# A change to a kernel

A Trainium2 kernel in raw Bass. Each change is traced through the code before it is run; then its result is given, and at the end why.

## The inputs

From the reference program:

~~~python
kernel_name = 'mk_gnn_preln_d4_gnn_r8_1c03f0'
~~~

The reference program's inputs, by name, type and shape:

~~~text
x: float32 [12500, 64]
src: int32 [200000]
dst: int32 [200000]
edge_attr_32: float32 [200000, 32]
edge_type_16: int32 [200000]
L0_gnn_weight: float32 [16, 64, 64]
L0_gnn_h_bias: float32 [64]
L0_gnn_loop_weight: float32 [64, 64]
L1_gnn_W: float32 [64, 128]
L1_gnn_b: float32 [64]
L2_gnn_W1: float32 [160, 128]
L2_gnn_b1: float32 [128]
L2_gnn_W2: float32 [128, 64]
L2_gnn_b2: float32 [64]
L2_gnn_Wn: float32 [64, 64]
L2_gnn_bn: float32 [64]
L3_gnn_u: float32 [256, 64]
L3_gnn_W1: float32 [96, 128]
L3_gnn_b1: float32 [128]
L3_gnn_W2: float32 [192, 64]
L3_gnn_b2: float32 [64]
~~~

## The kernel

This version passes the check below. Parts that the changes do not touch are left out, as marked.

~~~python
from contextlib import ExitStack
import concourse.bass as bass
from concourse import mybir
F32 = mybir.dt.float32
BF16 = mybir.dt.bfloat16
I32 = mybir.dt.int32
ALU = mybir.AluOpType
ACT = mybir.ActivationFunctionType
AX = mybir.AxisListType
DVE_ENGINE = mybir.EngineType.DVE
SP_ENGINE = mybir.EngineType.SP
ACT_ENGINE = mybir.EngineType.Activation
PE_ENGINE = mybir.EngineType.PE
P = 128
D = 64
FE = 32
H = 128
RELS = 16
DEG = D + FE
N = 12500
E = 200000
KW = 7
BLK = P * KW
NB = -(-N // BLK)
# ... lines 25 to 27 left out
TILES = 4
GE = P * TILES
PER = 8
SLOTS = 4
ITERS = -(-E // (GE * PER))
G = ITERS * PER
CH = -(-G // P)
# ... lines 35 to 38 left out
F8 = mybir.dt.float8e4
# ... lines 40 to 58 left out
DENSE_1 = 312
DENSE_EDGES = DENSE_1 * GE
DENSE_CH = -(-DENSE_1 // P)
HI = NPAD // P
PIECES, PIECE = 4, 25
CUTS = 2
HALF_ROWS = 50
UNIT_COLS = 10
WIDEST = 7
STRIP_COLS = 128
HOT_END = HI * WIDEST
HOT_W = HOT_END + (2 * HALF_ROWS - HI) * WIDEST
# ... lines 71 to 73 left out
TABLE_ROWS = DENSE_EDGES // ROW_STEP + SPARE_ROWS
PACKED = (TABLE_ROWS - 1) * ROW_STEP + P
# ... lines 76 to 81 stand in the diff
    for cols, shapes in PANEL_STRIPS:
        panels.append((cols, len(shapes), node, at))
        for shape in shapes:
# ... lines 85 to 98 left out
PANELS, STRIPS, FRAMES, RUNS, DENSE_NODES, COUNT_TILES, TABLE = lay_out()
def make_units():
    units, ends = [], []
    for strip, (_, _, begin, end) in enumerate(STRIPS):
# ... lines 103 to 110 left out
UNITS, STRIP_UNITS = make_units()
TILE_WIDTH = [width for width, tiles, _, _ in FRAMES for _ in range(tiles)]
UNIT_TILES = [held[-1][3] + held[-1][1] for _, held in UNITS]
QUADS = -(-COUNT_TILES // TILES)
LIST_CH = -(-COUNT_TILES // P)
CHECKED = STRIP_UNITS[0]
SEQUENCE = list(range(len(PANELS)))[::-1]
SPANS = ((29, 8), (72, 16), (116, 24), (164, 32), (201, 40), (242, 48), (290, 56), (335, 64), (380, 72), (384, 80),
         (G, P))
# ... lines 120 to 122 left out
def gnn_program(nc, x, src, dst, edge_attr, edge_type, w_rel, b_rel, w_loop, w_sum, b_sum,
# ... lines 124 to 131 left out
    counts = nc.dram_tensor("counts", [TABLE], F8).ap()
    packed = nc.dram_tensor("packed", [PACKED], I32).ap()
    list_table = nc.dram_tensor("list_table", [TABLE_ROWS, P], I32).ap()
    with ExitStack() as ctx:
        def sb(name, shape, dt=F32, scope=ctx):
            return scope.enter_context(nc.sbuf_tensor(name, shape, dt))
        held = []
        def sem(name):
            held.append(nc.alloc_semaphore(name=name))
            return held[-1]
# ... lines 142 to 146 left out
        acc = sb("acc", [P, ACC_W])
        rel_dst = sb("rel_dst", [P, (G + PER) * TILES])
        idx_src = sb("idx_src", [P, (G + PER) * TILES], I32)
# ... lines 150 to 153 left out
        control = [{n: sb(f"{n}{t}", [1, w], I32) for n, w in (("last", 1), ("last_block", 1), ("outs", 1), ("runs", 1),
                                                              ("first", 1), ("first_block", 1),
                                                              ("schedule", NB + 1))} for t in range(2)]
# ... lines 157 to 163 left out
        ident = sb("ident", [P, P])
# ... lines 165 to 174 left out
        layer0 = ExitStack()
        idx_rel = sb("idx_rel", [P, (G + PER) * TILES], I32, layer0)
        low_key = sb("low_key", [P, LIST_CH * P], BF16, layer0)
        frame_key = sb("frame_key", [P, LIST_CH * P], F32, layer0)
        count_iota = sb("count_iota", [P, HI * WIDEST], F16, layer0)
# ... lines 180 to 187 stand in the diff
            end_phase()
            first_nodes(nc, sem, xs, w0_parts, rel_table, ident, locals())
            end_phase()
        env = locals()
# ... lines 192 to 195 left out
        for layer in range(4):
# ... lines 197 to 201 left out
def setup(nc, sem, env):
    x, src, dst, edge_type = env["x"], env["src"], env["dst"], env["edge_type"]
    xs, ident, iota, ident_bf = env["xs"], env["ident"], env["iota"], env["ident_bf"]
# ... lines 205 to 207 left out
    w_edge, acc, base_row, passes = env["w_edge"], env["acc"], env["base_row"], env["passes"]
# ... lines 209 to 218 left out
    lists_ready = sem("setup_lists_ready")
# ... lines 220 to 229 left out
    with ExitStack() as scope:
        def sb(name, shape, dt=F32):
            return scope.enter_context(nc.sbuf_tensor(name, shape, dt))
# ... lines 233 to 243 stand in the diff
        all_in = sb("all_in", [P, 1])
        low_end, high_end = ACC_W - DENSE_CH * GE - 3 * LIST_CH * P, ACC_W - DENSE_CH * GE
        packed_i = acc[:, high_end:ACC_W].bitcast(I32).rearrange("p (c e) -> p c e", c=DENSE_CH)
# ... lines 247 to 250 left out
        group_of = sb("group_of", [P, CH])
        span = sb("span", [P, CH])
        lowest = sb("lowest", [P, CH])
# ... lines 254 to 263 left out
        row_ps = scope.enter_context(nc.psum_tensor("row_ps", [P, 512], F32))
# ... lines 265 to 272 left out
        idx_src, idx_rel, rel_dst = env["idx_src"], env["idx_rel"], env["rel_dst"]
        count_iota, control, ordered, masked = (env["count_iota"], env["control"], env["ordered"],
                                                env["masked"])
        list_cols = env["list_cols"]
        packed, list_table = env["packed"], env["list_table"]
# ... lines 278 to 285 stand in the diff
                nc.gpsimd.memset(raw_dst[:, CH - 1, :], int(PAD_DST)).then_inc(zeroed, 1)
                nc.gpsimd.memset(raw_src[:, CH - 1, :], 0).then_inc(zeroed, 1)
                nc.gpsimd.memset(raw_typ[:, CH - 1, :], 0).then_inc(zeroed, 1)
# ... lines 289 to 298 left out
                nc.gpsimd.iota(iteration[:, :].rearrange("b (i g) -> b i g", g=PER), [[1, ITERS], [0, PER]],
                               base=1, channel_multiplier=0,
# ... lines 301 to 385 left out
            def _(dve):
                done = [0]
                def link(ins):
                    done[0] += 1
                    ins.then_inc(chain, 1)
                    dve.wait_ge(chain, done[0])
# ... lines 392 to 423 left out
                link(nc.vector.tensor_copy(first_wide[:, :, :],
                                           first[:, 0:DENSE_CH].unsqueeze(2).to_broadcast([P, DENSE_CH, P])))
                dve.sem_inc(firsts_ready, 1)
# ... lines 427 to 433 stand in the diff
                link(nc.vector.tensor_tensor(inside[:, :, :], off_f[:, :, :], spread(span), ALU.is_lt))
                link(nc.vector.scalar_tensor_tensor(out=inside[:, :, :], in0=off_f[:, :, :], scalar=0.0,
# ... lines 436 to 441 stand in the diff
                link(nc.vector.tensor_scalar(all_in[:, :], sum_ps[:, 0:1], float(E), None, ALU.is_equal))
                link(nc.vector.scalar_tensor_tensor(out=fast[:, :], in0=sum_ps[:, 1:2], scalar=0.0,
                                                    in1=all_in[:, :], op0=ALU.is_equal, op1=ALU.mult))
# ... lines 445 to 449 left out
                link(nc.vector.tensor_scalar(base_f[:, :], first[:, :], fast[:, 0:1], None, ALU.mult))
                link(nc.vector.tensor_copy(base_wide[:, :, :],
# ... lines 452 to 457 stand in the diff
                                                    in1=w0_parts[:, 0, :], op0=ALU.mult, op1=ALU.subtract))
                link(nc.vector.tensor_copy(w0_parts[:, 1, :], w0[:, :]))
                nc.vector.tensor_tensor(w0_parts[:, 2, :], w0[:, :], w0_parts[:, 1, :], ALU.subtract)
# ... lines 461 to 465 left out
                link(nc.vector.tensor_copy(first_row[:, :], search_ps[:, 0:DENSE_1]))
                dve.wait_ge(turned, len(lists) + 1)
# ... lines 468 to 473 stand in the diff
                nc.vector.tensor_reduce(ready[:, :], iteration[:, :], AX.X, ALU.max).then_inc(ready_made, 1)
                dve.wait_ge(turned, len(lists) + 3)
# ... lines 476 to 480 left out
                dve.wait_ge(turned, len(lists) + 4)
# ... lines 482 to 485 left out
            def _(pe):
# ... lines 487 to 496 left out
                for n, (to, laid, c) in enumerate(lists):
                    if n >= 4:
                        pe.wait_ge(evacuated, n - 3)
                    if c == 0:
# ... lines 501 to 512 stand in the diff
                    last.then_inc(turned, 1)
                turn_rows()
                for c in range(CH):
# ... lines 516 to 519 left out
                for half in range(2):
                    nc.tensor.transpose(w_ps[0:D, half * D:(half + 1) * D],
                                        w_sum_raw[:, half * D:(half + 1) * D],
                                        ident[0:D, 0:D]).then_inc(turned, 1)
# ... lines 524 to 527 left out
            def _(act):
                act.wait_ge(edges_loaded, 9 * 16)
# ... lines 530 to 540 stand in the diff
                            bias=float(-P) if to is rel_dst else 0.0)
                    nc.scalar.copy(
                        to[:, c * GE:c * GE + groups * TILES].rearrange("p (g u) -> p u g", u=TILES),
                        turned_lists[:, :, 0:groups]).then_inc(evacuated, 1)
# ... lines 545 to 548 left out
    link(nc.vector.tensor_copy(control["last"][:, :], last_f[0:1, :]))
# ... lines 550 to 553 left out
    link(nc.vector.tensor_scalar(control["first"][:, :], ordered[0:1, :], float(ITERS - 1), None, ALU.mult))
# ... lines 555 to 557 left out
def first_nodes(nc, sem, xs, w0_parts, table, ident, env):
    step = sem("first_step")
# ... lines 560 to 564 left out
    high_ready = sem("first_high_ready")
# ... lines 566 to 572 left out
    groups_found = sem("first_groups_found")
    places_found = sem("first_places_found")
    acc, dst, list_table = env["acc"], env["dst"], env["list_table"]
    list_cols, list_group, frame_key = env["list_cols"], env["list_group"], env["frame_key"]
    first_row = env["first_row"]
    table_stored, lists_in = env["table_stored"], env["lists_in"]
# ... lines 579 to 587 stand in the diff
        def sb(n, shape, dt=F32):
            return scope.enter_context(nc.sbuf_tensor("first_" + n, shape, dt))
        def ps(n, shape):
            return scope.enter_context(nc.psum_tensor("first_" + n, shape, F32))
        mean = sb("mean", [P, KW])
        rstd = sb("rstd", [P, KW])
        xc = sb("xc", [P, KW, D])
# ... lines 595 to 597 left out
        rows = [sb(f"rows{k}", [P, RELS * D]) for k in range(KW)]
        group_i = sb("group_i", [P, LIST_CH], I32)
        below = acc[:, 0:LIST_CH * DENSE_1].rearrange("p (c g) -> p c g", c=LIST_CH)
        place_f = sb("place_f", [P, LIST_CH])
        place_i = sb("place_i", [P, LIST_CH], I32)
        group_rows = acc[:, 0:LIST_CH * GE].bitcast(I32).rearrange("p (c e) -> p c e", c=LIST_CH)
# ... lines 604 to 606 left out
        row_ps = [ps(f"row_ps{i}", [P, 1024]) for i in range(2)]
        with nc.Block() as block:
# ... lines 609 to 647 left out
            def _(act):
# ... lines 649 to 657 left out
                def copy_rows(b, s, more):
                    for k in range(KW):
# ... lines 660 to 666 left out
                        nc.scalar.copy(rows[k][:, :], row_ps[slot][:, :]).then_inc(rows_copied, 1)
# ... lines 668 to 672 left out
                copy_rows(NB - 2, 0, True)
                copy_rows(NB - 1, 1, False)
# ... lines 675 to 704 stand in the diff
                dve.sem_inc(low_ready, 1)
                def linker(at):
                    done = [0]
                    def link(ins):
                        done[0] += 1
                        ins.then_inc(step, 1)
                        dve.wait_ge(step, at + done[0])
                    return link
                def normalise(b, s, at):
                    xb = xs[:, bass.ds(b, 1), :].rearrange("p a (k f) -> p (a k) f", k=KW)
# ... lines 715 to 786 left out
            def _(sp):
                to = table.rearrange("(b k p r) f -> b k p (r f)", p=P, k=KW, r=RELS)
                for k in range(KW):
                    sp.sem_inc(stored[k], 16)
                with sp.Fori(0, NB) as b:
                    for k in range(KW):
                        sp.wait_ge(rows_copied, b * KW + k + 3)
                        sp.dma_start(to[bass.ds(b, 1), k].rearrange("a p f -> (a p) f"),
                                     rows[k][:, :]).then_inc(stored[k], 16)
                for k in range(KW):
                    sp.wait_ge(stored[k], 16 * NB + 16)
# ... lines 798 to 804 stand in the diff
def layer_phase(nc, sem, layer, env):
    name = f"layer{layer}_"
    mlp = layer == 2
    final = layer == 3
    dense = layer in (1, 3)
    build = layer == 0
    nxt = layer + 1
    paired = nxt in (1, 3)
    acc = env["acc"]
# ... lines 814 to 818 left out
    ident, ident_bf, iota = env["ident"], env["ident_bf"], env["iota"]
    xs, rel_dst, edge_attr, out = env["xs"], env["rel_dst"], env["edge_attr"], env["out"]
    counts, keep = env["counts"], env["keep"]
    list_cols, lists_in = env["list_cols"], env["lists_in"]
    low_key, frame_key, count_iota = env["low_key"], env["frame_key"], env["count_iota"]
    control = env["control"][0 if layer == 0 else 1]
# ... lines 825 to 831 stand in the diff
    PARTS = 11
    PART_STEPS = (((0,), (), (1, 2, 3, 4), (), (5, 6), (7, 8), (9, 10)) if dense else
# ... lines 834 to 836 left out
    first_step = {}
    for b in range(NB - 1):
        if not dense:
            first_step[b] = BLOCK_ENDS[b] - FIRST * PER
        else:
            ready = 0
            for k, n in enumerate(SEQUENCE):
                cols, held, node, _ = PANELS[n]
# ... lines 845 to 865 left out
    acc_added = sem(name + "acc_added")
    cleared = sem(name + "cleared")
    shifted = sem(name + "shifted")
    if layer in (0, 2):
# ... lines 870 to 879 left out
    if build:
        ones_ready = sem(name + "ones_ready")
# ... lines 882 to 888 left out
        evacuated = sem(name + "evacuated")
        counts_stored = [sem(name + f"counts_stored{j}") for j in range(2)]
# ... lines 891 to 896 stand in the diff
        piece_done = sem(name + "piece_done")
        low_copied = sem(name + "low_copied")
# ... lines 899 to 927 left out
    with ExitStack() as scope:
        def sb(n, shape, dt=F32):
            return scope.enter_context(nc.sbuf_tensor(name + n, shape, dt))
        def ps(n, shape=(P, 512), dt=F32):
            return scope.enter_context(nc.psum_tensor(name + n, list(shape), dt))
        if mlp:
# ... lines 934 to 940 stand in the diff
            sum_ps = [ps(f"sum_ps{i}") for i in range(2)]
            window_iota = ps("window_iota")[:, 0:P]
# ... lines 943 to 950 left out
        else:
            sum_ps = [ps(f"sum_ps{i}") for i in range(2)]
            window_iota = ps("window_iota")[:, 0:P]
        stage_rows = {0: D, 1: DEG + 1, 2: H, 3: DEG + 1}[layer]
        stage = sb("stage", [P, BLK])
        mean = sb("mean", [P, KW])
        rstd = sb("rstd", [P, KW])
        if not final:
            xc = sb("xc", [P, KW, D])
# ... lines 960 to 964 left out
        rows = sb("rows", [P, KW, D + 2 * H]) if nxt == 2 else None
        zero_rows = sb("zero_rows", [P, H]) if nxt == 2 else None
        post_ps = ps("post_ps")
        own_ps = post_ps
        ht_ps = ps("ht_ps") if mlp else post_ps
        row_ps = [ps(f"row_ps{i}")[:, 0:D + 2 * H] for i in range(2)] if nxt == 2 else None
        out_w = D + 1 if nxt == 2 else D
        stores = 1 if final else 2
        steps = {0: 9, 1: 12, 2: 10, 3: 1}[layer]
        halves = [range(0, 4), range(4, KW)]
        out_blocks = out[0:(NB - 1) * BLK, :].rearrange("(b k p) f -> b p k f", p=P, k=KW)
# ... lines 976 to 983 stand in the diff
            cover = sb("cover", [P, -(-LIST_CH // TILES)])
            ones = sb("ones", [P, P])
            last_f = sb("last_f", [P, 1])
            unit_ps = [ps(f"unit_ps{i}", (P, 1024)) for i in range(2)]
            cert_ps, cover_ps = unit_ps[0][:, 0:1], unit_ps[0][:, 1:2]
# ... lines 989 to 996 stand in the diff
            units_before, u, spent = [0], 0, 0
            for q in range(NG):
                share_by = min(max(q + 1 - BEGIN, 0), END - BEGIN)
# ... lines 1000 to 1011 left out
        if dense:
            RING = 3
# ... lines 1014 to 1060 left out
        with nc.Block() as block:
# ... lines 1062 to 1091 left out
            def _(sp):
# ... lines 1093 to 1147 left out
                def load_piece(s):
# ... lines 1149 to 1151 left out
                    of = counts[at:at + held * P * HI * cols].rearrange("(s p w) -> p s w", s=held, p=P)
# ... lines 1153 to 1156 left out
                def load_pairs(s):
                    of = slice(-(-s * PIECE // KW), min(-(-(s + 1) * PIECE // KW), NB))
# ... lines 1159 to 1163 left out
                        if s < RING:
                            load_piece(s)
# ... lines 1166 to 1175 stand in the diff
                            load_attr(NIT, first, q + SLOTS - NG, None)
                        for k in stored_at.get(q, []):
# ... lines 1178 to 1219 left out
                sp.sem_inc(branch_begun, 1)
            @block.scalar
            def _(act):
                if mlp:
                    act.sem_inc(flip_ready, 1)
                act.sem_inc(stored, 16 * stores)
                if layer == 0:
                    act.sem_inc(attr_ready, SLOTS)
# ... lines 1228 to 1233 stand in the diff
                    act.sem_inc(rows_copied, 2)
                def place_attr(n, g):
                    j = g % SLOTS
                    act.wait_ge(attr_in[g], n * 16 + 16)
# ... lines 1238 to 1243 stand in the diff
                    nc.scalar.copy(attr_t[g % 2][:, :], attr_ps)
                    nc.scalar.copy(sel_t[g % 2][:, :], sel_ps).then_inc(flip_ready, 1)
# ... lines 1246 to 1248 left out
                def relu(n, g):
                    act.wait_ge(pre_added, n * PER + g + DONE)
                    nc.scalar.activation(msg[g][:, :, :], msg[g][:, :, :], ACT.Relu).then_inc(relu_ready, 1)
                def take_keys(m):
                    of = CHUNKS[m]
                    at = slice(of[0] * P, (of[-1] + 1) * P)
                    act.wait_ge(keys_turned, 2 * m + 1)
                    nc.scalar.activation(low_key[:, at], unit_ps[m % 2][:, 0:len(of) * P], ACT.Copy,
                                         bias=-1.0).then_inc(keys_out, 1)
# ... lines 1258 to 1358 left out
                if build:
                    place_attr(0, 0)
# ... lines 1361 to 1366 stand in the diff
                            evacuate(u)
                        if q in parts_at:
# ... lines 1369 to 1406 left out
            def _(dve):
                nc.vector.tensor_scalar(window_iota, iota[:, :], masked[:, 0:1], None, ALU.add).then_inc(shifted, 1)
                if layer == 0:
                    nc.vector.memset(stage[D:D + 1, :], 1.0)
                if nxt == 2:
                    nc.vector.memset(ht[D:DEG + 1, :], 0.0).then_inc(ht_zeroed, 1)
                    dve.wait_ge(ht_zeroed, 1)
                if not final:
                    nc.vector.memset(ht[D:D + 1, :], 1.0)
# ... lines 1416 to 1426 stand in the diff
                                          post_ps[:, 0:DEG + 1]).then_inc(fold_copied, 1)
                    dve.wait_ge(folded, 1)
                    nc.vector.tensor_copy(wp3a[:, 0:D], post_ps[0:DEG + 1, 128:128 + D]).then_inc(fold_ready, 1)
                    dve.wait_ge(fold_ready, 1)
                nc.vector.memset(acc[0:sums, :], 0.0).then_inc(cleared, 1)
                dve.sem_inc(acc_added, 2)
# ... lines 1433 to 1459 left out
                def edges(n, p, i):
# ... lines 1461 to 1469 left out
                    else:
                        select(n, i, 0)
                        bases = load_bases(DVE_ENGINE, p, i * PER)
                        for t in range(PER):
                            if t + 1 < PER:
# ... lines 1475 to 1480 stand in the diff
                    at = slice(of[0], of[-1] + 1)
                    if m == 0:
                        dve.wait_ge(lists_in, 16 * LIST_CH)
                    if m >= 2:
                        dve.wait_ge(keys_turned, 2 * (m - 1))
                    def link(ins):
                        unpacks[0] += 1
                        ins.then_inc(unpack_step, 1)
                        dve.wait_ge(unpack_step, unpacks[0])
                    raw = frame_key[:, of[0] * P:(of[-1] + 1) * P].bitcast(I32).rearrange("p (c e) -> p c e", c=n)
                    hi, lo, node = [room_of(m, t, I32)[:, 0:n, :] for t in range(3)]
                    rel, inside, key = [room_of(m, t, F32)[:, 0:n, :] for t in range(3, 6)]
# ... lines 1493 to 1574 left out
                    def link(ins):
                        done[0] += 1
                        ins.then_inc(step, 1)
                        dve.wait_ge(step, m * steps + done[0])
# ... lines 1579 to 1664 left out
                if mlp:
                    for q in range(3):
                        select_group(q)
                    for q in range(LAST_STEP):
# ... lines 1669 to 1678 left out
                        if q in parts_at:
                            if parts_at[q][0][0] == 0:
                                dve.wait_ge(acc_added, min(q, NG) + 2)
                            node_parts(*parts_at[q])
                if build:
                    unpacks, checks, certs = [0], [0], [0]
                    select_group(0)
                    for q in range(NG):
                        if q % PER == 0:
# ... lines 1688 to 1693 stand in the diff
                        check_to(units_before[q + 1])
                        if q in parts_at:
                            if parts_at[q][0][0] == 0:
                                dve.wait_ge(acc_added, q + 2)
# ... lines 1698 to 1736 left out
                if mlp:
                    first = nc.s_assert_within(load_first(dve), min_val=0, max_val=ITERS - 1,
                                               skip_runtime_bounds_check_because="the table holds iterations")
                    for g in range(3):
                        select(NIT, first, g)
                run(dve, DVE_ENGINE, edges, nodes, next_window)
            @block.tensor
# ... lines 1744 to 1750 stand in the diff
                    nc.tensor.matmul(post_ps[0:DEG + 1, 128:128 + D], sq[:, :, :].rearrange(
                        "p k f -> p (k f)")[:, 0:DEG + 1], wp3b[:, :], start=True, stop=True).then_inc(folded, 1)
                    pe.wait_ge(fold_ready, 1)
                if mlp:
                    pe.sem_inc(flipped, SLOTS)
                    pe.sem_inc(pre_ready, SLOTS)
# ... lines 1757 to 1776 left out
                def sum_up(n, g, span=P):
# ... lines 1778 to 1786 left out
                    rows = 2 * D if dense else sums
# ... lines 1788 to 1791 left out
                def edges(n, p, i):
                    for t in range(PER):
                        if mlp:
# ... lines 1795 to 1800 stand in the diff
                    if m >= 2:
                        pe.wait_ge(keys_out, 2 * (m - 1))
# ... lines 1803 to 1807 left out
                def count_unit(u):
                    _, held = UNITS[u]
# ... lines 1810 to 1905 left out
                    hidden(NIT, 0)
                if build:
# ... lines 1908 to 1913 stand in the diff
                                count_unit(u)
                        if q in parts_at:
# ... lines 1916 to 1933 left out
def kernel(**inputs):
# ... lines 1935 to 1940 left out
    for name in _INS:
        a = _np.ascontiguousarray(inputs[name])
        arrays[f"in_{name}_dram"] = a
        args.append(nc.dram_tensor(f"in_{name}_dram", a.shape, _mybir.dt.from_np(a.dtype),
# ... lines 1945 to 1949 left out
~~~

## The check

Each version is built for the chip and then run in the instruction-level simulator with its race detector on. The run must end, and the outputs must be finite and agree with the reference within bounds. A version can fail by a data race, a semaphore race, a deadlock, NaN or inf, wrong values, a read of memory that it has not written, or a refusal by the build. The simulator fills memory that was never written with NaN and refuses most reads of bytes that still belong to an earlier tile.

## Change 1, to the kernel above

~~~diff
--- before.py
+++ after.py
@@ -76,6 +76,7 @@
 NO_NODE = 1 << 16
 BLOCK_ENDS = (107, 151, 184, 212, 237, 259, 279, 298, 316, 333, 349, 364, 379)
 COUNT_MAX = 15.5
+EARLY, EARLY_NODES = 24, 64
 HIGH = 4096.0
 def lay_out():
     panels, strips, frames, runs, node, tile, at = [], [], [], [], 0, 0, 0
@@ -180,8 +181,13 @@
         list_cols = sb("list_cols", [P, 3, LIST_CH], F32, layer0)
         list_group = sb("list_group", [P, LIST_CH], F32, layer0)
         first_row = sb("first_row", [P, DENSE_1], F32, layer0)
+        early_room = sb("early_room", [P, HALF_ROWS * STRIP_COLS], F32, layer0)
+        early_x = early_room[:, 0:EARLY * TILES * D].rearrange("p (g u f) -> p g u f", g=EARLY, u=TILES)
+        rel_key = sb("rel_key", [P, EARLY * TILES], F32, layer0)
+        early_row = sb("early_row", [1, EARLY], I32, layer0)
         table_stored = nc.alloc_semaphore(name="table_stored")
         lists_in = nc.alloc_semaphore(name="lists_in")
+        early_in = nc.alloc_semaphore(name="early_in")
         with ExitStack() as early:
             w0_parts = sb("w0_parts", [P, 3, D + RELS * D], BF16, early)
             setup(nc, sem, locals())
@@ -233,11 +239,13 @@
         raw_dst = sb("raw_dst", [P, CH, GE], I32)
         raw_src = sb("raw_src", [P, CH, GE], I32)
         raw_typ = sb("raw_typ", [P, CH, GE], I32)
-        dst_f = sb("dst_f", [P, CH, GE])
-        src_f = sb("src_f", [P, CH, GE])
+        dst_f, src_f, inside = [env["early_room"][:, t * CH * GE:(t + 1) * CH * GE].rearrange("p (c e) -> p c e", c=CH)
+                                for t in range(3)]
         row_f = sb("row_f", [P, CH, GE])
         off_f = sb("off_f", [P, CH, GE])
-        inside = sb("inside", [P, CH, GE])
+        key_f = sb("key_f", [P, 1, GE])
+        typ_f = sb("typ_f", [P, 1, GE])
+        late = sb("late", [P, 1])
         first = sb("first", [P, CH])
         base_f = sb("base_f", [P, CH])
         in_span = sb("in_span", [P, 2])
@@ -278,8 +286,9 @@
         table_stored, first_row = env["table_stored"], env["first_row"]
         passes_f, ordered_row, spare = env["passes_f"], env["ordered_row"], env["spare"]
         fast = ordered[0]
+        rel_key, early_row = env["rel_key"], env["early_row"]
         lists = ([(idx_src, src_f, c) for c in range(CH)] + [(idx_rel, row_f, c) for c in range(CH)]
-                 + [(rel_dst, off_f, c) for c in range(CH)])
+                 + [(rel_dst, off_f, c) for c in range(CH)] + [(rel_key, key_f, 0)])
         with nc.Block() as block:
             @block.gpsimd
             def _(pool):
@@ -427,7 +436,7 @@
                 def spread(t):
                     return t[:, :].unsqueeze(2).to_broadcast([P, CH, GE])
                 link(nc.vector.tensor_tensor(off_f[:, :, :], dst_f[:, :, :], spread(first), ALU.subtract))
-                dve.wait_ge(lists_ready, 2)
+                dve.wait_ge(lists_ready, 3)
                 nc.vector.scalar_tensor_tensor(out=row_f[:, :, :], in0=src_f[:, :, :], scalar=float(RELS),
                                                in1=row_f[:, :, :], op0=ALU.mult,
                                                op1=ALU.add).then_inc(lists_ready, 1)
@@ -436,6 +445,11 @@
                                                     in1=inside[:, :, :], op0=ALU.is_ge, op1=ALU.mult))
                 link(nc.vector.tensor_reduce(in_span[:, 0:1], inside[:, :, :], AX.XY, ALU.add))
                 link(nc.vector.tensor_tensor(lowest[:, :], first[:, :], lowest[:, :], ALU.is_lt))
+                link(nc.vector.tensor_scalar(late[:, :], group_of[:, 0:1], float(EARLY), None, ALU.is_lt))
+                link(nc.vector.scalar_tensor_tensor(out=late[:, :], in0=first[:, 0:1],
+                                                    scalar=float(EARLY_NODES - P // RELS), in1=late[:, :],
+                                                    op0=ALU.is_gt, op1=ALU.mult))
+                link(nc.vector.tensor_tensor(lowest[:, 0:1], lowest[:, 0:1], late[:, :], ALU.max))
                 link(nc.vector.tensor_reduce(in_span[:, 1:2], lowest[:, :], AX.X, ALU.max))
                 dve.sem_inc(span_ready, 1)
                 dve.wait_ge(span_summed, 1)
@@ -452,6 +466,10 @@
                                            base_f[:, :].unsqueeze(2).to_broadcast([P, CH, NB])))
                 nc.vector.tensor_tensor(off_f[:, :, :], dst_f[:, :, :], spread(base_f),
                                         ALU.subtract).then_inc(lists_ready, 1)
+                dve.wait_ge(lists_ready, 5)
+                nc.vector.scalar_tensor_tensor(out=key_f[:, :, :], in0=off_f[:, 0:1, :], scalar=float(RELS),
+                                               in1=typ_f[:, :, :], op0=ALU.mult,
+                                               op1=ALU.add).then_inc(lists_ready, 1)
                 dve.wait_ge(loaded, 16 * LOADS)
                 link(nc.vector.tensor_scalar(w0_parts[:, 0, :], w0[:, :], 1.0 / HIGH, None, ALU.mult))
                 link(nc.vector.scalar_tensor_tensor(out=w0[:, :], in0=w0[:, :], scalar=1.0 / HIGH,
@@ -468,6 +486,8 @@
                 link(nc.vector.tensor_copy(base_row[:, :], row_ps[0:1, 0:CH * P]))
                 nc.vector.tensor_scalar(ordered_row[:, :], row_ps[0:1, 0:CH * P], spare[0:1, 0:1], None, ALU.add)
                 nc.vector.memset(base_row[:, G:G + PER], P)
+                nc.vector.tensor_scalar(early_row[:, :], row_ps[0:1, 0:EARLY], float(RELS),
+                                        float((EARLY_NODES - P // RELS) * RELS), ALU.mult, ALU.min)
                 link(nc.vector.scalar_tensor_tensor(out=iteration[:, :], in0=row_ps[0:NB, 0:G],
                                                     scalar=block_end[0:NB, 0:1], in1=iteration[:, :],
                                                     op0=ALU.is_lt, op1=ALU.mult))
@@ -501,12 +521,14 @@
                         if to is idx_src:
                             pe.wait_ge(lists_ready, 1)
                         if to is idx_rel:
-                            pe.wait_ge(lists_ready, 3)
+                            pe.wait_ge(lists_ready, 4)
+                        if to is rel_key:
+                            pe.wait_ge(lists_ready, 6)
                         if to is rel_dst:
                             pe.wait_ge(span_ready, 1)
                             nc.tensor.matmul(sum_ps[:, 0:2], ones[:, :], in_span[:, :], start=True,
                                              stop=True).then_inc(span_summed, 1)
-                            pe.wait_ge(lists_ready, 4)
+                            pe.wait_ge(lists_ready, 5)
                     view = laid[:, c, :].rearrange("g (p u) -> g u p", u=TILES)
                     for u in range(TILES):
                         last = nc.tensor.transpose(turn_ps[n % 4][:, u * P:(u + 1) * P], view[:, u, :], ident[:, :])
@@ -530,11 +552,12 @@
                 nc.scalar.copy(dst_f[:, :, :], raw_dst[:, :, :]).then_inc(dst_ready, 1)
                 nc.scalar.copy(src_f[:, :, :], raw_src[:, :, :]).then_inc(lists_ready, 1)
                 nc.scalar.copy(row_f[:, :, :], raw_typ[:, :, :]).then_inc(lists_ready, 1)
+                nc.scalar.copy(typ_f[:, :, :], raw_typ[:, 0:1, :]).then_inc(lists_ready, 1)
                 for n, (to, _, c) in enumerate(lists):
                     act.wait_ge(turned, n + 1)
                     turned_lists = turn_ps[n % 4][:, :].rearrange("p (u g) -> p u g", u=TILES)
-                    groups = min(P, G - c * P)
-                    if c == 0:
+                    groups = EARLY if to is rel_key else min(P, G - c * P)
+                    if c == 0 and to is not rel_key:
                         nc.scalar.activation(
                             to[:, G * TILES:(G + PER) * TILES].rearrange("p (g u) -> p u g", u=TILES),
                             turned_lists[:, :, 0:PER], ACT.Copy,
@@ -579,9 +602,7 @@
     SEARCH = 4
     SEARCHES = [range(c, min(c + SEARCH, LIST_CH)) for c in range(0, LIST_CH, SEARCH)]
     groups_in = [sem(f"first_groups_in{i}") for i in range(len(SEARCHES))]
-    GROUPS_FROM, GROUPS_EACH = 2, 3
-    FOUND_IN = 6 + len(SEARCHES)
-    FETCHED = 6
+    AHEAD = 28
     STEPS = 9
     NORM_STEPS = 8
     with ExitStack() as scope:
@@ -675,30 +696,27 @@
             @block.gpsimd
             def _(pool):
                 lists = frame_key[:, :].bitcast(I32).rearrange("p (c e) -> p c e", c=LIST_CH)
-                fetched = 0
-                for b in range(NB):
-                    pool.wait_ge(high_ready, b + 1)
-                    if b == GROUPS_FROM:
-                        pool.wait_ge(groups_found, 1)
-                    if b >= GROUPS_FROM:
-                        of = dst[0:E // GE * GE].rearrange("(g e) -> g e", e=GE)
-                        begun = (b - GROUPS_FROM) * GROUPS_EACH
-                        for c in range(begun, min(begun + GROUPS_EACH, LIST_CH)):
-                            nc.gpsimd.indirect_dma_start(
-                                group_rows[:, c, :], None, of,
-                                bass.IndirectOffsetOnAxis(ap=group_i[:, c:c + 1], axis=0)
-                            ).then_inc(groups_in[c // SEARCH], 16)
-                    if b < FOUND_IN:
-                        continue
-                    if b == FOUND_IN:
-                        pool.wait_ge(places_found, 1)
-                        pool.wait_ge(table_stored, 16)
-                    for c in range(fetched, min(fetched + FETCHED, LIST_CH)):
+                x, idx_src, early_x = env["x"], env["idx_src"], env["early_x"]
+                def gather_x(tiles):
+                    for t in tiles:
                         nc.gpsimd.indirect_dma_start(
-                            lists[:, c, :], None, list_table,
-                            bass.IndirectOffsetOnAxis(ap=place_i[:, c:c + 1], axis=0)).then_inc(lists_in, 16)
-                    fetched = min(fetched + FETCHED, LIST_CH)
-                assert fetched == LIST_CH
+                            early_x[:, t // TILES, t % TILES, :], None, x,
+                            bass.IndirectOffsetOnAxis(ap=idx_src[:, t:t + 1], axis=0)).then_inc(env["early_in"], 16)
+                gather_x(range(AHEAD))
+                pool.wait_ge(groups_found, 1)
+                of = dst[0:E // GE * GE].rearrange("(g e) -> g e", e=GE)
+                for c in range(LIST_CH):
+                    nc.gpsimd.indirect_dma_start(
+                        group_rows[:, c, :], None, of,
+                        bass.IndirectOffsetOnAxis(ap=group_i[:, c:c + 1], axis=0)
+                    ).then_inc(groups_in[c // SEARCH], 16)
+                gather_x(range(AHEAD, EARLY * TILES))
+                pool.wait_ge(places_found, 1)
+                pool.wait_ge(table_stored, 16)
+                for c in range(LIST_CH):
+                    nc.gpsimd.indirect_dma_start(
+                        lists[:, c, :], None, list_table,
+                        bass.IndirectOffsetOnAxis(ap=place_i[:, c:c + 1], axis=0)).then_inc(lists_in, 16)
             @block.vector
             def _(dve):
                 dve.sem_inc(own_added, 1)
@@ -798,7 +816,8 @@
 def norm_steps(nc, link, xb, mean, var, xc, sq):
     link(nc.vector.tensor_reduce(mean, xb, AX.X, ALU.add))
     link(nc.vector.tensor_scalar(mean, mean, 1.0 / D, None, ALU.mult))
-    link(nc.vector.tensor_tensor(xc[:, :, :], xb, mean.unsqueeze(2).to_broadcast([P, KW, D]), ALU.subtract))
+    link(nc.vector.tensor_tensor(xc[:, :, :], xb, mean.unsqueeze(2).to_broadcast(list(xb.shape)),
+                                 ALU.subtract))
     link(nc.vector.tensor_tensor(sq[:, :, :], xc[:, :, :], xc[:, :, :], ALU.mult))
     link(nc.vector.tensor_reduce(var, sq[:, :, :], AX.X, ALU.add))
     link(nc.vector.tensor_scalar(var, var, 1.0 / D, EPS, ALU.mult, ALU.add))
@@ -825,7 +844,7 @@
     ordered, masked = (env["ordered"][0 if layer == 0 else 1], env["masked"][0 if layer == 0 else 1])
     width = H if mlp else D
     sums = D + FE + 1 if layer == 0 else width
-    FIRST = DENSE_1 // PER if dense else 0
+    FIRST = DENSE_1 // PER if dense else EARLY // PER if build else 0
     NIT = ITERS - 1 - FIRST
     NG = NIT * PER
     STEPS = PIECES * CUTS * len(PANELS) if dense else NG
@@ -891,6 +910,17 @@
         certified = sem(name + "certified")
         cert_summed = sem(name + "cert_summed")
         control_step = sem(name + "control_step")
+        early_w_in = sem(name + "early_w_in")
+        early_attr_in = [sem(name + f"early_attr_in{j}") for j in range(2)]
+        early_placed = sem(name + "early_placed")
+        early_step = sem(name + "early_step")
+        early_var = sem(name + "early_var")
+        early_std = sem(name + "early_std")
+        early_ready = sem(name + "early_ready")
+        early_summed = sem(name + "early_summed")
+        early_added = sem(name + "early_added")
+        early_out = sem(name + "early_out")
+        early_final = sem(name + "early_final")
     if dense:
         pair_in = [sem(name + f"pair_in{s}") for s in range(PIECES)]
         piece_in = [sem(name + f"piece_in{j}") for j in range(3)]
@@ -934,7 +964,7 @@
             acc = sb("hidden_acc", [P, ACC_W])
         idx_slot = [sb(f"idx{g}", [P, TILES], I32) for g in range(PER)]
         msg = [sb(f"msg{g}", [P, TILES, 2 * D], F16) if dense else
-               sb(f"msg{g}", [P, TILES, P if layer == 0 else width]) for g in range(PER)]
+               sb(f"msg{g}", [P, TILES, width if layer else DEG + 1]) for g in range(PER)]
         sel = [sb(f"sel{j}", [P, TILES, P], F16 if dense else F32) for j in range(SLOTS)]
         attr = [sb(f"attr{j}", [P, TILES * FE]) for j in range(SLOTS)] if layer in (0, 2) else None
         if mlp:
@@ -976,8 +1006,13 @@
         if build:
             HOT, STAGES = 3, 2
             low_hot = [sb(f"low_hot{j}", [P, TILES, P], BF16) for j in range(HOT)]
-            frame_hot = [sb(f"frame_hot{j}", [P, TILES, HOT_W], BF16) for j in range(HOT)]
-            strip = [sb(f"strip{j}", [P, 2 * HALF_ROWS * STRIP_COLS], F8) for j in range(STAGES)]
+            hot_words = TILES * HOT_W // 2
+            hot_room = sb("hot_room", [P, HOT * hot_words])
+            frame_hot = [hot_room[:, j * hot_words:(j + 1) * hot_words].bitcast(BF16).rearrange(
+                "p (u c) -> p u c", u=TILES) for j in range(HOT)]
+            strip_bytes = 2 * HALF_ROWS * STRIP_COLS
+            strip = [env["early_room"][:, j * strip_bytes // 4:(j + 1) * strip_bytes // 4].bitcast(F8)
+                     for j in range(STAGES)]
             cert = sb("cert", [P, STRIP_COLS])
             direct = sb("direct", [P, 2 * CHECKED])
             found = sb("found", [P, 2])
@@ -989,8 +1024,30 @@
             def room_of(m, t, dt):
                 return strip[m % 2][:, t * 2048:(t + 1) * 2048].bitcast(dt).rearrange("p (c e) -> p c e", c=TILES)
             CHUNKS = [range(c, min(c + TILES, LIST_CH)) for c in range(0, LIST_CH, TILES)]
-            CHUNK_EVERY, BEGIN, END = 2, 12, NG - 4
-            chunk_at = {1 + CHUNK_EVERY * m: m for m in range(len(CHUNKS))}
+            CHUNK_EVERY, BEGIN, END = 2, EARLY + 14, NG - 4
+            CHUNK_FROM = EARLY + 3
+            early_x, rel_key, early_row = env["early_x"], env["rel_key"], env["early_row"]
+            ends = [0, RELS * EARLY_NODES, RELS * (EARLY_NODES + D)]
+            for words in 2 * [TILES * (DEG + 1)] + 2 * [TILES * P] + 2 * [TILES * FE]:
+                ends.append(ends[-1] + words)
+            assert ends[-1] <= HOT * hot_words
+            in_hot = [hot_room[:, a:b] for a, b in zip(ends, ends[1:])]
+            by_rel = in_hot[0][0:DEG + 1, :].rearrange("p (n r) -> p n r", r=RELS)
+            early_w = in_hot[1][0:D, :]
+            early_msg = [at.rearrange("p (u f) -> p u f", u=TILES) for at in in_hot[2:4]]
+            early_sel = [at.rearrange("p (u n) -> p u n", u=TILES) for at in in_hot[4:6]]
+            early_attr = in_hot[6:8]
+            early_mean = sb("early_mean", [P, TILES])
+            early_rstd = sb("early_rstd", [P, TILES])
+            early_xc = sb("early_xc", [P, TILES, D])
+            early_sq = sb("early_sq", [P, TILES, D])
+            early_rest = sb("early_rest", [P, EARLY_NODES])
+            early_ps = [unit_ps[j][0:DEG + 1, 0:P] for j in range(2)]
+            early_out_ps = unit_ps[0][0:D, 512:512 + EARLY_NODES]
+            EARLY_STEPS = 7
+            assert EARLY % PER == 0 and P // RELS == SPANS[0][1] and EARLY <= SPANS[0][0]
+            assert EARLY + 4 < min(first_step.values())
+            chunk_at = {CHUNK_FROM + CHUNK_EVERY * m: m for m in range(len(CHUNKS))}
             assert max(chunk_at) < BEGIN
             weight = [sum(tiles * (3 * width + 11) for width, tiles, _, _ in held) +
                       6 * sum(width for width, _, _, _ in held) + 12 for _, held in UNITS]
@@ -1166,10 +1223,20 @@
                 first = sp.snap(load_first(sp))
                 for g in range(PER):
                     load_idx(first, g)
+                def load_early(e):
+                    if e >= 2:
+                        sp.wait_ge(early_placed, e - 1)
+                    sp.dma_start(early_attr[e % 2][:, :], groups[e]).then_inc(early_attr_in[e % 2], 16)
                 if build:
+                    sp.dma_start(early_w[:, :].rearrange("i (r o) -> i r o", r=RELS),
+                                 env["w_rel"].rearrange("r i o -> i r o")).then_inc(early_w_in, 16)
+                    load_early(0)
+                    load_early(1)
                     for q in range(SLOTS):
                         load_attr_group(q)
                     for q in range(NG):
+                        if q + 2 < EARLY:
+                            load_early(q + 2)
                         if q + SLOTS < NG:
                             load_attr_group(q + SLOTS)
                         else:
@@ -1228,6 +1295,9 @@
                     for g in range(PER):
                         nc.scalar.activation(msg[g][:, :, D + FE:D + FE + 1],
                                              ident[:, 0:TILES].unsqueeze(2), ACT.Copy, bias=1.0, scale=0.0)
+                    for j in range(2):
+                        nc.scalar.activation(early_msg[j][:, :, D + FE:D + FE + 1],
+                                             ident[:, 0:TILES].unsqueeze(2), ACT.Copy, bias=1.0, scale=0.0)
                 if not final:
                     act.sem_inc(ht_ready, 1)
                 if nxt == 2:
@@ -1238,6 +1308,15 @@
                     act.wait_ge(summed, n * PER + g + SLOT_PER)
                     nc.scalar.copy(msg[g][:, :, D:D + FE],
                                    attr[j][:, :].rearrange("p (u f) -> p u f", u=TILES)).then_inc(attr_ready, 1)
+                def place_early(e):
+                    act.wait_ge(early_attr_in[e % 2], 16 * (e // 2) + 16)
+                    if e >= 2:
+                        act.wait_ge(early_summed, e - 1)
+                    nc.scalar.copy(early_msg[e % 2][:, :, D:D + FE],
+                                   early_attr[e % 2][:, :].rearrange("p (u f) -> p u f", u=TILES)
+                                   ).then_inc(early_placed, 1)
+                    act.wait_ge(early_var, e + 1)
+                    nc.scalar.activation(early_rstd[:, :], early_rstd[:, :], ACT.Sqrt).then_inc(early_std, 1)
                 def copy_flipped(n, g):
                     act.wait_ge(flipped, n * PER + g + 1 + SLOTS)
                     act.wait_ge(pre_ready, n * PER + g + 3)
@@ -1361,6 +1440,8 @@
                     for q in range(NG):
                         if q + 1 < NG:
                             place_attr((q + 1) // PER, (q + 1) % PER)
+                        if q < EARLY:
+                            place_early(q)
                         if q in chunk_at:
                             take_keys(chunk_at[q])
                         for u in range(units_before[q], units_before[q + 1]):
@@ -1416,11 +1497,10 @@
                 if nxt == 2:
                     nc.vector.memset(zero_rows[:, :], 0.0).then_inc(zero_ready, 1)
                 if build:
-                    for j in range(HOT):
-                        nc.vector.memset(frame_hot[j][:, :, HOT_END:HOT_W], 1.0).then_inc(ones_ready, 1)
                     nc.vector.memset(cert[:, :], 0.0).then_inc(ones_ready, 1)
                     nc.vector.memset(ones[:, :], 1.0).then_inc(ones_ready, 1)
-                    dve.wait_ge(ones_ready, HOT + 2)
+                    nc.vector.memset(by_rel[:, :, :], 0.0).then_inc(ones_ready, 1)
+                    dve.wait_ge(ones_ready, 3)
                 if build:
                     dve.wait_ge(fold_turned, 1)
                     nc.vector.tensor_copy(sq[:, :, :].rearrange("p k f -> p (k f)")[:, 0:DEG + 1],
@@ -1475,6 +1555,54 @@
                                 select(n, i, t + 1)
                             add_sums(n, t, bases[t])
                     dve.wait_ge(acc_added, (n + 1) * PER + 2)
+                def make_early(e):
+                    done = [e * EARLY_STEPS]
+                    def link(ins):
+                        done[0] += 1
+                        ins.then_inc(early_step, 1)
+                        dve.wait_ge(early_step, done[0])
+                    if e == 0:
+                        dve.wait_ge(env["early_in"], 16 * EARLY * TILES)
+                    norm_steps(nc, link, early_x[:, e, :, :], early_mean[:, :], early_rstd[:, :], early_xc, early_sq)
+                    dve.sem_inc(early_var, 1)
+                    if e >= 2:
+                        dve.wait_ge(early_summed, e - 1)
+                    nc.vector.tensor_tensor(
+                        early_sel[e % 2][:, :, :],
+                        rel_key[:, e * TILES:(e + 1) * TILES].unsqueeze(2).to_broadcast([P, TILES, P]),
+                        window_iota.unsqueeze(1).to_broadcast([P, TILES, P]), ALU.is_equal).then_inc(early_ready, 1)
+                    dve.wait_ge(early_std, e + 1)
+                    link(nc.vector.reciprocal(early_rstd[:, :], early_rstd[:, :]))
+                    nc.vector.scalar_tensor_tensor(
+                        out=early_msg[e % 2][:, :, 0:D], in0=early_xc[:, :, :], scalar=0.0,
+                        in1=early_rstd[:, :].unsqueeze(2).to_broadcast([P, TILES, D]), op0=ALU.max,
+                        op1=ALU.mult).then_inc(early_ready, 1)
+                def load_early_bases(e):
+                    _, values = nc.values_load_multi_w_load_instructions(
+                        early_row[0:1, e:e + PER], engines=[DVE_ENGINE], min_val=0,
+                        max_val=(EARLY_NODES - P // RELS) * RELS,
+                        skip_runtime_bounds_check_because="the row is bounded where it is made")
+                    return values
+                def add_early(e, base):
+                    dve.wait_ge(early_summed, e + 1)
+                    if e:
+                        dve.wait_ge(early_added, e)
+                    to = by_rel[:, :, :].rearrange("p n r -> p (n r)")[:, bass.ds(base, P)]
+                    nc.vector.tensor_tensor(to, to, early_ps[e % 2], ALU.add).then_inc(early_added, 1)
+                def finish_early(groups_added):
+                    dve.wait_ge(early_added, EARLY)
+                    nc.vector.tensor_reduce(early_rest[D:DEG + 1, :], by_rel[D:DEG + 1, :, :], AX.X,
+                                            ALU.add).then_inc(early_final, 1)
+                    dve.wait_ge(early_final, 1)
+                    dve.wait_ge(acc_added, groups_added + 2)
+                    dve.wait_ge(early_out, 1)
+                    for rows, more in ((slice(D, DEG + 1), early_rest[D:DEG + 1, :]), (slice(0, D), early_out_ps)):
+                        to = acc[rows, 0:EARLY_NODES]
+                        nc.vector.tensor_tensor(to, to, more, ALU.add).then_inc(early_final, 1)
+                    dve.wait_ge(early_final, 3)
+                    for j in range(HOT):
+                        nc.vector.memset(frame_hot[j][:, :, HOT_END:HOT_W], 1.0).then_inc(ones_ready, 1)
+                    dve.wait_ge(ones_ready, HOT + 3)
                 def unpack(m):
                     of = CHUNKS[m]
                     n = len(of)
@@ -1688,6 +1816,16 @@
                             bases = load_ordered(DVE_ENGINE, FIRST * PER + q)
                         if q + 1 < NG:
                             select_group(q + 1)
+                        if q < EARLY:
+                            if q % PER == 0:
+                                next_early = load_early_bases(q)
+                            make_early(q)
+                        if 0 < q <= EARLY:
+                            add_early(q - 1, early_bases[(q - 1) % PER])
+                        if q < EARLY and q % PER == 0:
+                            early_bases = next_early
+                        if q == EARLY + 2:
+                            finish_early(q)
                         if q in chunk_at:
                             unpack(chunk_at[q])
                         hots_to(quads_before[q], quads_before[q + 1])
@@ -1744,7 +1882,7 @@
             def _(pe):
                 pe.sem_inc(summed, PER)
                 if build:
-                    pe.wait_ge(ones_ready, HOT + 2)
+                    pe.wait_ge(ones_ready, 3)
                     nc.tensor.transpose(post_ps[:, 0:DEG + 1], wp3a[:, :], ident[0:DEG + 1, 0:DEG + 1]
                                         ).then_inc(fold_turned, 1)
                     pe.wait_ge(fold_copied, 1)
@@ -1795,6 +1933,22 @@
                             flip(n + (t + 2) // PER, (t + 2) % PER)
                             hidden(n + (t + 1) // PER, (t + 1) % PER)
                         sum_up(n, t)
+                def sum_early(e):
+                    pe.wait_ge(early_ready, 2 * e + 2)
+                    pe.wait_ge(early_placed, e + 1)
+                    if e >= 2:
+                        pe.wait_ge(early_added, e - 1)
+                    for u in range(TILES):
+                        last = nc.tensor.matmul(early_ps[e % 2], early_msg[e % 2][:, u, :], early_sel[e % 2][:, u, :],
+                                                start=u == 0, stop=u == TILES - 1)
+                    last.then_inc(early_summed, 1)
+                def weigh_early():
+                    pe.wait_ge(early_added, EARLY)
+                    pe.wait_ge(early_w_in, 16)
+                    for r in range(RELS):
+                        last = nc.tensor.matmul(early_out_ps, early_w[:, r * D:(r + 1) * D], by_rel[0:D, :, r],
+                                                start=r == 0, stop=r == RELS - 1)
+                    last.then_inc(early_out, 1)
                 def turn_keys(m):
                     of = CHUNKS[m]
                     pe.wait_ge(unpacked, m + 1)
@@ -1908,6 +2062,10 @@
                     for q in range(LAST_STEP):
                         if q < NG:
                             sum_up(q // PER, q % PER, span_of(FIRST * PER + q))
+                            if q < EARLY:
+                                sum_early(q)
+                            if q == EARLY + 1:
+                                weigh_early()
                             if q in chunk_at:
                                 turn_keys(chunk_at[q])
                             for u in range(units_before[q], units_before[q + 1]):
~~~

### Trace

1. The diff, hunk by hunk.
- Constants: `EARLY, EARLY_NODES = 24, 64`.
- Program: `early_room` (6400 fp32 words), its view `early_x`, `rel_key`, `early_row`, semaphore `early_in`.
- Setup: `dst_f`, `src_f`, `inside` become views of `early_room`; new `key_f`, `typ_f`, `late`; a 13th entry in `lists`; `lists_ready` thresholds renumbered; a `late` term in `lowest`; `early_row` read from `row_ps`.
- `first_nodes`: Pool loop rewritten, `high_ready` waits dropped, 96 gathers of `x` added, four constants removed.
- `norm_steps`: broadcast shape taken from `xb`.
- Layer 0: `FIRST` = 3, eleven semaphores, `msg` width 128 to 97, `frame_hot` inside `hot_room`, `strip` inside `early_room`, early buffers inside `hot_room`, `early_ps` and `early_out_ps` inside `unit_ps`, chunks moved to `EARLY + 3`.
- Engine loops: `load_early`, `place_early`, `make_early`, `add_early`, `finish_early`, `sum_early`, `weigh_early`; `ones_ready` renumbered.

2. Sizes. ITERS = ceil(200000/4096) = 49, G = 392, CH = 4. Three setup views take 3 × 2048 = 6144 of 6400 words. `early_x` takes 24·4·64 = 6144. Two strips take 2 × 12800 = 25600 bytes, exactly the room. NB = 14 and HI = 98, so HOT_W = 700, `hot_words` = 1400, and `hot_room` is 4200 words. `ends` runs 0, 1024, 2048, 2436, 2824, 3336, 3848, 3976, 4104, so the assert holds.

3. SBUF space. In layer 0, `early_room` replaces the strips and `hot_room` replaces `frame_hot`. `msg` saves 8·4·31·4 = 3968 bytes, against about 2816 new bytes. Setup grows by about 5.6 KB and `first_nodes` by about 26 KB; those totals cannot be formed because ACC_W and many buffers are left out. This stays a residual risk.

4. `lists_ready`. ACT gives 1 (`src_f`), 2 (`row_f`), 3 (`typ_f`). DVE waits 3 and gives 4 (`row_f`), then 5 (`off_f`), waits 5, and gives 6 (`key_f`). PE waits 1, 4, 5 and 6 for the four kinds of list. Can another increment meet a threshold early? DVE adds nothing before 3, and ACT is strict FIFO, so no.

5. The 13th list. At n = 12 PE waits `evacuated` 9, meaning list 8 has left `turn_ps[0]`. ACT waits `turned` 13 and copies 24 groups into `to[:, 0:96]`, the width of `rel_key`. `c == 0 and to is not rel_key` skips the pad write, which would exceed it. Later DVE waits use `len(lists) + k`, so they move along with the list.

6. Key and base. The key is off·16 + type; a span of 8 gives keys 0..127. `early_row` is base·16 capped at 56·16 = 896, and 896 + 128 = 1024 equals the width of `by_rel`. Do groups beyond node 56 occur? `late` then clears `fast`. The first block's 896 nodes end near group 107, which fits dst growing as the square of the edge fraction; group 23 then begins near node 43, below 56.

7. Pool in `first_nodes`. `idx_src` is complete after setup's `end_phase()`. The removed `high_ready` waits guarded no buffer that Pool writes: `group_rows` still waits `groups_found`, and `lists` still waits `places_found` and `table_stored`. Whether omitted lines use `FOUND_IN` or the other removed names is not visible. `early_in` is allocated outside `sem`, as `lists_in` is, and DVE waits 16·96 = 1536, the total of all gathers. No partial count is trusted, which meets the Trainium skill's DMA page warning about several DMAs sharing one semaphore.

8. Early loads on SP. `load_early(2)` waits `early_placed` 1, so buffer 0 has been read. ACT waits 16·(e//2) + 16 per parity: 16, 16, 32, ..., 192 at e = 23. The load for e+2 is issued at step e, and `place_early(e)` needs only the load from step e−2, so there is no cycle. `early_w` is awaited through `early_w_in` before PE reads it.

9. `make_early`. The printed `norm_steps` has six links, and the reciprocal makes seven = EARLY_STEPS. At e = 0 `early_step` reaches 7; e = 23 starts at 161. DVE raises `early_var` after the sixth link waited. ACT does the Sqrt and raises `early_std`, and only then does the reciprocal run. `early_sel` and `early_msg` slots wait `early_summed` e−1, so sum e−2 has finished. ACT wrote the ones column earlier on its own FIFO, before `early_placed`. `early_sel` has one PSUM input (`window_iota`) and one SBUF input, which is legal.

10. PE against DVE. At e = 2 PE waits `early_added` 1, so bank reuse is safe. At q = 12 DVE does select 13, make 12, add 11; PE does sum_up 12 and sum_early 12, having already done sum_early 11. ACT's place 12 needs `early_var` 13 and `early_summed` 11, both from earlier work or from the first half of make 12. Is there a circular wait? Beyond earlier work, make 12's second half needs only ACT, and ACT needs only make's first half. At q = 23 PE sums the last; at q = 24 DVE adds it; at q = 25 PE weighs after `early_added` 24; at q = 26 DVE finishes.

11. PSUM. `sum_ps` 2 banks, `window_iota` 1, `post_ps` 1, `unit_ps` 2 × 2: eight. `early_out_ps` sits in columns 512 to 575, the second bank of `unit_ps[0]`. Could `turn_keys(0)` hit it? It waits `unpacked` 1, and DVE unpacks at q = 27, after `early_final` 3. The 16 accumulating matmuls open with `start` at r = 0 and share the bank with nothing live.

12. `finish_early`. It waits `acc_added` 28 at q = 26: initial 2 plus adds 0..25, the same formula the node parts use later in that iteration. Partitions 64 to 96 are summed over r into `early_rest[64:97]` and awaited before use. Rows 0 to 63 take the PSUM product. The feature order 64, 32, 1 matches `acc`.

13. Reuse of `hot_room`. The closing memsets cover parts of `by_rel` and the early slots. `early_out` shows PE has read weights and sums; `early_added` 24 implies every sum and hence every ACT read. `early_final` covers DVE's own reduce. PE's first wait of 3 on `ones_ready` counts cert, ones and `by_rel`; the later three increments come after, so nothing else can meet it. First hot columns follow BEGIN = 38, after q = 26; the offset from first chunk to BEGIN is 11 as before (1 to 12, now 27 to 38).

14. Reuse of `early_room`. `unpack` first writes `strip` at q = 27; DVE's last read of `early_x` is in make 23, closed by its links. Setup's views end at the phase barrier.

15. `FIRST` = 3. NIT = 45, NG = 360; first parts begin at 107 − 24 = 83, last at 355. Printed build lines use `FIRST * PER + q` for bases and spans. The Pool gathers and `load_attr_group` are left out, so their offset cannot be read. `msg` of 97 columns equals `sums`, the printed row count.

16. Weighing. No printed line yields a fault. The riskiest access is the reuse of `hot_room` and `unit_ps` after the early groups, closed by `dve.wait_ge(early_out, 1)`, `early_final` 3 and the later `unpacked` wait. What remains is unseen: SBUF room in setup and `first_nodes`, names used in omitted lines, and group offsets. The forecast is a pass.

Verdict before the run: it passes the check (chance of passing: 75 in 100).

### Result

The version passed the check. It also gave the right result on a Trainium2 chip.

## Why change 1 passed

A near version failed with a data race:

~~~text
PsumBankConflict: PSUM bank conflict (core 0): PE WRITE(layer0_post_ps) and the earlier DVE READ(layer0_post_ps) both use PSUM bank 3, partitions 0-31, and nothing orders them: the earlier instruction is DVE instruction #271 and engine PE is only synchronized with DVE instructions through #270.
Prior Instruction I-12002 : DVE TensorTensor out=[dt.float32@layer0_hot_room_set:R[DVE_tmp_12005][[4200, 97], [1, 128]]] in=[dt.float32@layer0_hot_room_set:R[DVE_tmp_12005][[4200, 97], [1, 128]], dt.float32@layer0_post_ps_set:[[512, 97], [1, 128]]] op=AluOpType.add  update:S[layer0_early_added]++1
[cut]
~~~

From that version to this one:

~~~diff
--- before.py
+++ after.py
@@ -1043,6 +1043,6 @@
             early_sq = sb("early_sq", [P, TILES, D])
             early_rest = sb("early_rest", [P, EARLY_NODES])
-            early_ps = [post_ps[0:DEG + 1, j * P:(j + 1) * P] for j in range(2)]
-            early_out_ps = post_ps[0:D, 2 * P:2 * P + EARLY_NODES]
+            early_ps = [unit_ps[j][0:DEG + 1, 0:P] for j in range(2)]
+            early_out_ps = unit_ps[0][0:D, 512:512 + EARLY_NODES]
             EARLY_STEPS = 7
             assert EARLY % PER == 0 and P // RELS == SPANS[0][1] and EARLY <= SPANS[0][0]
~~~

The easiest place to break is the overlap of PE and DVE on the early sums. DVE runs `make_early(q)` and then `add_early(q - 1, ...)`. PE enters `sum_early(e)` after `pe.wait_ge(early_ready, 2 * e + 2)`, and from e = 2 also after `pe.wait_ge(early_added, e - 1)`, which covers adds 0 to e − 2. Add e − 1 may therefore still be reading while PE writes sum e.

That is sound only if the two parities lie in different banks. `early_ps = [unit_ps[j][0:DEG + 1, 0:P] for j in range(2)]` gives this: each `unit_ps` tile is 1024 fp32, two banks, so the parities never share one. `early_out_ps` has another bank, and `weigh_early` waits for `early_added` 24.

The near version put both parities into `post_ps`, one 512-column bank at different columns. Its message shows a DVE add reading `layer0_post_ps` and updating `early_added`, against a PE write of the same bank 3, partitions 0-31, with PE ordered only through DVE #270 and the add being #271. The PE instruction is likely a `sum_early` matmul, since `weigh_early` waits for every add.

The deciding rule is the Trainium skill's PSUM page: a TensorE write and a VectorE read on one bank and quadrant collide even at disjoint columns. The near version on a chip: not run.

The trace in hindsight. The forecast was right. One count is off: step 1 says eleven semaphores in layer 0, but `early_attr_in` is a list of two, so the eleven names make twelve. 

Step 10 decided it with the `early_added` wait, together with step 11's bank count. Step 10 says bank reuse is safe but does not ask whether add e − 1 can run beside sum e, nor say that the two parities need separate banks. That is the risk the near version met.

The passing run settles step 3's open space totals, step 7's doubt about `FOUND_IN` and the other removed names, and step 15's unseen group offsets for this build. Steps 3, 7 and 15 rested partly on left-out lines; step 6's node estimate rested on an assumed growth of dst. The recounted 4200 words of `hot_room` agree with the stride in the message.

To carry over. When a double-buffered matmul output is placed in PSUM and the wait covers only the use two steps back, check that the two slots lie in different banks or quadrants, because disjoint columns of one bank and quadrant still collide between TensorE and VectorE.
